# A change to a kernel

A Trainium2 kernel in raw Bass. Each change is traced through the code before it is run; then its result is given, and at the end why.

## The inputs

From the reference program:

~~~python
kernel_name = 'mk_decoder_postln_d1_seqx_r8_d62d4e'
~~~

The reference program's inputs, by name, type and shape:

~~~text
x: float32 [64, 128, 128]
ctx_768: float32 [64, 77, 96]
L0_attn_attention_mask: float32 [4, 128]
L0_attn_rel_embeddings: float32 [64, 128]
L0_attn_Wq: float32 [128, 128]
L0_attn_bq: float32 [128]
L0_attn_Wk: float32 [128, 128]
L0_attn_bk: float32 [128]
L0_attn_Wv: float32 [128, 128]
L0_attn_bv: float32 [128]
L0_attn_Wo: float32 [128, 128]
L0_attn_bo: float32 [128]
L0_attn_ln_scale: float32 [128]
L0_attn_ln_bias: float32 [128]
L0_xattn_W_d2v: float32 [128, 96]
L0_xattn_b_d2v: float32 [128]
L0_xattn_W_img: float32 [128, 128]
L0_xattn_b_img: float32 [128]
L0_xattn_W_txt: float32 [128, 128]
L0_xattn_b_txt: float32 [128]
L0_xattn_W_att0: float32 [64, 128]
L0_xattn_b_att0: float32 [64]
L0_xattn_W_att1: float32 [64, 128]
L0_xattn_b_att1: float32 [64]
L0_xattn_W_f1: float32 [512, 256]
L0_xattn_b_f1: float32 [512]
L0_xattn_W_f2: float32 [128, 512]
L0_xattn_b_f2: float32 [128]
L0_ffn_Wg: float32 [4, 128, 4]
L0_ffn_bg: float32 [4, 4]
L0_ffn_W1: float32 [4, 128, 512]
L0_ffn_b1: float32 [4, 512]
L0_ffn_W2: float32 [4, 512, 128]
L0_ffn_b2: float32 [4, 128]
~~~

## The kernel

This version passes the check below. Parts that the changes do not touch are left out, as marked.

~~~python
import math
from contextlib import ExitStack
import numpy as np
import concourse.bass as bass
from concourse import mybir
F32 = mybir.dt.float32
F16 = mybir.dt.float16
BF16 = mybir.dt.bfloat16
ALU = mybir.AluOpType
ACT = mybir.ActivationFunctionType
AX_X = mybir.AxisListType.X
AX_XY = mybir.AxisListType.XY
RMAX = bass.bass_isa.ReduceOp.max
P = 128
B, S, H = 64, 128, 128
NB = 4
NBLK = B // NB
TOK = NB * S
NH = 16
DH = H // NH
SPAN = 32
MAX_REL = 64
ATT_SCALE = -1.0 / math.sqrt(3.0 * DH)
HG = 4
UNITS = NB * NH // HG
UPB = NH // HG
NG = NH // HG
K3 = 3 * HG * DH
WIN = 2 * S - 1
ROWX = 2 * NG * 2 * NB
RPC = TOK // ROWX
CHUNKS = S // RPC
TILES = 4 * NG
# ... lines 34 to 43 stand in the diff
def by_dve(c):
    return sum(1 for k, f in DVE_CHUNKS if k <= c)
def row_x(kind, g, j, b):
    return ((kind * NG + g) * 2 + j) * NB + b
class Count:
    def __init__(self, sem, per, credit=0):
        self.sem, self.per, self.credit = sem, per, credit
    def at(self, i, n):
        return i * self.per + (n + self.credit)
def position_buckets():
    mid = SPAN // 2
    r = np.arange(-(S - 1), S)
    def bucket(rel):
        size = np.where(np.abs(rel) < mid, mid - 1, np.abs(rel)).astype(np.float64)
        log = np.ceil(np.round(np.log(size / mid) / math.log((MAX_REL - 1) / mid) * (mid - 1), 5)) + mid
        return np.where(size <= mid, size, log * np.sign(rel)).astype(int)
    c2p = np.clip(bucket(r) + SPAN, 0, 2 * SPAN - 1)
    p2c = np.clip(-bucket(-r) + SPAN, 0, 2 * SPAN - 1)
    return c2p, p2c
def runs(column):
    out, at = [], 0
# ... lines 65 to 69 left out
        at = end
    return out
def hold(eng, spare, sem, value):
    eng.wait_ge(sem, value)
    eng.sem_inc(spare, 1)
# ... lines 75 to 83 left out
def attention_stage(nc, held, dr, X):
    with ExitStack() as ctx:
        def sb(name, shape, dt=F32):
            return ctx.enter_context(nc.sbuf_tensor("a_" + name, shape, dt))
        def bank(name, dt=F32):
            return ctx.enter_context(nc.psum_tensor("a_" + name, [P, 512], dt))
        def sem(name):
            return held.enter_context(nc.semaphore("a_" + name))
        Wq, Wk, Wv, Wo = (sb(n, [P, H]) for n in ("Wq", "Wk", "Wv", "Wo"))
        bq, bk = sb("bq", [P, 1]), sb("bk", [P, 1])
        bkS = sb("bkS", [K3, NG])
        bv_all, bo_all, scale_all, bias_all = (sb(n, [P, H]) for n in ("bv_all", "bo_all", "scale_all", "bias_all"))
        ident = sb("ident", [P, P])
        half = sb("half", [P, NB])
        window = sb("window", [P, WIN], F16)
        table = sb("table", [P, NG, 2, 2, P], F16)
        low_rows = sb("low_rows", [P, 1])
        group_mask = sb("group_mask", [P, HG])
        XB = sb("XB", [P, NB, H])
        xT = sb("xT", [P, S, NB])
        QH, QL, KH, KL = (sb(n, [P, TOK], F16) for n in ("QH", "QL", "KH", "KL"))
        QN, KN = (sb(n, [P, NG, S, NB], F16) for n in ("QN", "KN"))
        QS = sb("QS", [P, NG, NB, S], F16)
        KD = sb("KD", [P, NG, HG, NB, S], F16)
        HM = sb("HM", [P, 2, TOK], F16)
# ... lines 109 to 115 stand in the diff
        ET = sb("ET", [P, 3, HG, S])
        rs = sb("rs", [P, 2, NH])
        On = sb("On", [P, 2, H])
        OT = sb("OT", [P, 2, S])
        XO, XL, R = (sb(n, [P, NB, H]) for n in ("XO", "XL", "R"))
        st = sb("st", [P, NB, 6])
        mv = sb("mv", [P, NB, 2])
        rstd = sb("rstd", [P, NB])
        flat = POS[:, :, :, :].rearrange("p f x r -> p (f x r)")
        rel, relT, pos = flat[0:2 * SPAN, 0:H], flat[:, 128:192], flat[:, 192:256]
        WkS = flat[:, 256:640].rearrange("p (g n) -> p g n", g=NG)
        PK = flat[0:K3, 640:896].rearrange("p (g n) -> p g n", g=NG)
        D = flat[0:K3, 896:1152].rearrange("p (g k n) -> p g k n", g=NG, k=2)
        c32 = flat[0:K3, 1152:1160].rearrange("p (k g) -> p k g", k=2)
        rows3 = flat[:, 1160:1172].rearrange("p (a g) -> p a g", a=3)
        col4 = flat[:, 1172:1300].rearrange("p (a n) -> p a n", a=4)
        onecol = flat[:, 1300:1332]
        term = flat[:, 1332:1335]
        flat16 = AB[:, :, :, :, :, :].rearrange("p s k g j b -> p (s k g j b)")
# ... lines 135 to 140 left out
        bG = [bank("G0"), bank("G1")]
        bS = [bank("S0"), bank("S1")]
        bE = [bank("E0"), bank("E1")]
        bO = bank("O")
        bM = bank("M")
        loaded, consts = sem("loaded"), sem("consts")
        tab_ps, tab, built = sem("tab_ps"), sem("tab"), sem("built")
        xb, xT_ps, xT_ok, v_ps, vn_ok, v_ok, kd_ok = (
            Count(sem(n), 1) for n in ("xb", "xT_ps", "xT_ok", "v_ps", "vn_ok", "v_ok", "kd_ok"))
        qk_ps, hi_ok, lo_ok = (Count(sem(n), 2) for n in ("qk_ps", "hi_ok", "lo_ok"))
        qn_in, kn_in = Count(sem("qn_in"), 16 * 3 * NG), Count(sem("kn_in"), 16 * 3 * NG)
        a_ps, hm_ok = Count(sem("a_ps"), TILES), Count(sem("hm_ok"), TILES)
        ab_ok = Count(sem("ab_ok"), TILES, credit=2)
        g_ps = Count(sem("g_ps"), CHUNKS)
        ga_ok = Count(sem("ga_ok"), len(ACT_CHUNKS))
        gd_ok = Count(sem("gd_ok"), len(DVE_CHUNKS))
        s_ps = Count(sem("s_ps"), UNITS)
        t_ok = Count(sem("t_ok"), UNITS, credit=2)
        p_ok = Count(sem("p_ok"), len(EARLY_MAX))
        e_ok = Count(sem("e_ok"), UNITS, credit=3)
# ... lines 161 to 166 stand in the diff
        ot_ok = Count(sem("ot_ok"), NB)
        w_ps = Count(sem("w_ps"), NB, credit=2)
        x_ok = Count(sem("x_ok"), 2)
        r_ok = Count(sem("r_ok"), 1, credit=1)
        link_s = Count(sem("link"), 7, credit=1)
        var_ok = Count(sem("var_ok"), 2)
        rstd_ok = Count(sem("rstd_ok"), 2)
        spare_pool, spare_dve, spare_sp = sem("spare_pool"), sem("spare_dve"), sem("spare_sp")
        block = ctx.enter_context(nc.Block())
        c2p_col, p2c_col = position_buckets()
        loads = [(dr["rel"], rel), (dr["Wk"], Wk[:, :]), (dr["bk"].rearrange("(p a) -> p a", a=1), bk[:, :])]
        loads += [(dr["bk"].rearrange("(g p) -> p g", g=NG), bkS[32 * a:32 * a + 32, :]) for a in range(3)]
        loads += [(dr["bq"].rearrange("(p a) -> p a", a=1), bq[:, :]), (dr["Wq"], Wq[:, :]), (dr["Wv"], Wv[:, :]),
                  (dr["bv"].rearrange("(a n) -> a n", a=1).to_broadcast([P, H]), bv_all[:, :])]
        late = [(dr["x"].rearrange("b s h -> s b h"), X[:, 0:B, :]), (dr["Wo"], Wo[:, :]),
                (dr["bo"].rearrange("(a n) -> a n", a=1).to_broadcast([P, H]), bo_all[:, :]),
                (dr["ln_scale"].rearrange("(a n) -> a n", a=1).to_broadcast([P, H]), scale_all[:, :]),
                (dr["ln_bias"].rearrange("(a n) -> a n", a=1).to_broadcast([P, H]), bias_all[:, :])]
        EARLY, LOADS = 16 * len(loads), 16 * (len(loads) + len(late))
        @block.sync
        def _(sp):
            def stack_queries(i, nxt):
                if nxt:
                    hold(sp, spare_sp, a_ps.sem, a_ps.at(i, TILES))
# ... lines 191 to 214 left out
        def _(pool):
# ... lines 216 to 226 left out
            def spread_keys(i, nxt):
                if nxt:
                    hold(pool, spare_pool, s_ps.sem, s_ps.at(i, UNITS))
# ... lines 230 to 232 left out
                for h in range(HG):
# ... lines 234 to 236 left out
            def values_out(i, nxt):
                if nxt:
                    hold(pool, spare_pool, pv.sem, pv.at(i, UNITS))
                hold(pool, spare_pool, vn_ok.sem, vn_ok.at(i, 1 + nxt))
                pool.tensor_copy(V[:, :, :, 0:DH], VN[:, :, :, :]).then_inc(v_ok.sem, 1)
            n = 2
            def const(ins):
                nonlocal n
                n += 1
                ins.then_inc(consts, 1)
                pool.wait_ge(consts, n)
            identity(pool, ident[:, :], P, consts, 0)
            const(pool.memset(rows3, 1.0))
            const(pool.memset(col4, 0.0))
            const(pool.affine_select(out=rows3, in_=rows3, compare_op=ALU.is_ge, fill=0.0, base=0,
                                     pattern=[[-32, 3], [-DH, HG]], channel_multiplier=1))
            const(pool.affine_select(out=rows3, in_=rows3, compare_op=ALU.is_ge, fill=0.0, base=DH - 1,
                                     pattern=[[32, 3], [DH, HG]], channel_multiplier=-1))
            const(pool.affine_select(out=col4, in_=col4, compare_op=ALU.not_equal, fill=1.0, base=0,
                                     pattern=[[-32, 4], [-1, 32]], channel_multiplier=1))
            const(pool.memset(term, 0.0))
            const(pool.affine_select(out=term[:, 2:3], in_=term[:, 2:3], compare_op=ALU.not_equal, fill=1.0,
                                     base=-(K3 + 1), pattern=[[0, 1]], channel_multiplier=1))
            const(pool.memset(term[32:64, 0:1], -1.0))
            const(pool.memset(term[64:96, 1:2], -1.0))
            const(pool.memset(low_rows[:, :], 0.0))
            const(pool.memset(low_rows[32:64, :], 1.0))
            const(pool.memset(low_rows[96:128, :], 1.0))
            const(pool.memset(PS, 0.0))
# ... lines 266 to 271 stand in the diff
            pool.wait_ge(loaded, LOADS)
            copy_block(0, 0)
            pool.wait_ge(built, BUILT)
            spread_keys(0, 0)
            values_out(0, 0)
            def power(i, n):
                pool.wait_ge(var_ok.sem, var_ok.at(i, n + 1))
                pool.tensor_tensor(rstd[:, :], rstd[:, :], half[:, :], ALU.pow).then_inc(rstd_ok.sem, 1)
            def take_max(i, u):
                hold(pool, spare_pool, t_ok.sem, t_ok.at(i, u + 1))
                pool.tensor_tensor(T[:, u % 3, :, :], T[:, u % 3, :, :],
                                   nm[:, u % 3, :].rearrange("p (h a) -> p h a", a=1).to_broadcast([P, HG, S]),
                                   ALU.subtract).then_inc(p_ok.sem, 1)
            def body(i, first=False, last=False):
                if not last:
                    copy_block(i, 1)
                if not first:
                    power(i - 1, 0)
                for u in range(UNITS):
# ... lines 291 to 305 left out
        def _(pe):
            def transposes(i, nxt):
# ... lines 308 to 310 left out
                for b in range(NB):
                    last = pe.transpose(bM[:, b * S:(b + 1) * S], XB[:, b, :], ident[:, :])
                last.then_inc(xT_ps.sem, 1)
            def project_qk(i, nxt):
                pe.wait_ge(xT_ok.sem, xT_ok.at(i, 1 + nxt))
                pe.matmul(bG[0][:, :], Wq[:, :], xT[:, ::-1, :], start=True, stop=True).then_inc(qk_ps.sem, 1)
                pe.matmul(bG[1][:, :], Wk[:, :], xT[:, :, :], start=True, stop=True).then_inc(qk_ps.sem, 1)
            def project_v(i, nxt):
                for b in range(NB):
                    last = pe.matmul(bM[:, b * S:(b + 1) * S], xT[:, :, b], Wv[:, :], start=True, stop=True)
                last.then_inc(v_ps.sem, 1)
            def bucket_tile(i, nxt, n):
                kind, g, j = n // (2 * NG), n // 2 % NG, n % 2
                if n < 2:
                    pe.wait_ge(lo_ok.sem, lo_ok.at(i, 2 * nxt + n + 1))
                else:
                    pe.wait_ge(ab_ok.sem, ab_ok.at(i, TILES * nxt + n - 1))
                if n == 0:
                    pe.wait_ge(qn_in.sem, qn_in.at(i, qn_in.per * (1 + nxt)))
                if n == 2 * NG:
                    pe.wait_ge(kn_in.sem, kn_in.at(i, kn_in.per * (1 + nxt)))
                pe.matmul(bG[n % 2][:, :], table[:, g, kind, j, :], (QN, KN)[kind][:, g, :, :],
                          start=True, stop=True).then_inc(a_ps.sem, 1)
            def position_chunk(i, nxt, c):
# ... lines 335 to 340 stand in the diff
                    pe.wait_ge(ga_ok.sem, ga_ok.at(i, ga_ok.per * nxt + by_act(c - 2)))
                    pe.wait_ge(gd_ok.sem, gd_ok.at(i, gd_ok.per * nxt + by_dve(c - 2)))
                for r in range(RPC):
                    at = c * RPC + r
                    for f in range(2):
                        last = pe.matmul(banks[f][:, r * ROWX:(r + 1) * ROWX], window[64 * f:64 * f + 64, at:at + S],
                                         AB[64 * f:64 * f + 64, at, :, :, :, :], start=True, stop=True)
                last.then_inc(g_ps.sem, 1)
            def scores(i, u):
                b, g = u // UPB, u % UPB
                pe.wait_ge(t_ok.sem, t_ok.at(i, u - 1))
                dst = bS[u % 2]
                pe.matmul(dst[:, :], QS[0:K3, g, b, :], KD[0:K3, g, :, b, :], start=True, stop=False,
                          skip_group_check=True)
                for h in range(HG):
                    last = pe.matmul(dst[:, h * S:(h + 1) * S], POS[:, h // 2, row_x(0, g, h % 2, b), :], ident[:, :],
                                     start=False, stop=h == HG - 1, is_transpose=True, skip_group_check=True)
# ... lines 358 to 378 stand in the diff
                if b == 0 and not last:
                    pe.wait_ge(vn_ok.sem, vn_ok.at(i, 2))
                if b == 0 and last:
                    pe.wait_ge(r_ok.sem, r_ok.at(i, 0))
                pe.transpose(bM[:, b * S:(b + 1) * S], On[:, b % 2, :], ident[:, :]).then_inc(ot_ps.sem, 1)
            def out_project(i, b):
                pe.wait_ge(ot_ok.sem, ot_ok.at(i, b + 1))
                pe.matmul(bM[:, b * H:(b + 1) * H], OT[:, b % 2, :], Wo[:, :], start=True, stop=True)\
                    .then_inc(w_ps.sem, 1)
            pe.wait_ge(consts, CONSTS)
# ... lines 389 to 394 stand in the diff
            transposes(0, 0)
            pe.wait_ge(tab, 2)
            pe.matmul(bO[:, 64:64 + 2 * SPAN], Wk[:, :], relT, start=True, stop=True)
            for g in range(NG):
                last = pe.matmul(bE[0][0:K3, g * 64:(g + 1) * 64], WkS[:, g, :], relT, start=True, stop=True)
            last.then_inc(tab_ps, 1)
            pe.wait_ge(tab, 5)
            project_qk(0, 0)
            project_v(0, 0)
            pe.wait_ge(tab, TAB)
            for n in range(2 * NG):
                kind, g = n // NG, n % NG
                last = pe.matmul((bS + bE)[n // 2][:, n % 2 * 256:n % 2 * 256 + 256], PS[:, kind, g, :],
                                 table[0:K3, g, kind, :, :], start=True, stop=True)
            last.then_inc(tab_ps, 1)
            pe.wait_ge(built, BUILT)
            for n in range(TILES):
                bucket_tile(0, 0, n)
            for c in range(CHUNKS):
                position_chunk(0, 0, c)
            def body(i, last=False):
                pe.wait_ge(ga_ok.sem, ga_ok.at(i, ga_ok.per))
                pe.wait_ge(gd_ok.sem, gd_ok.at(i, gd_ok.per))
                pe.wait_ge(kd_ok.sem, kd_ok.at(i, 1))
                for u in range(UNITS + TAIL):
                    if u < UNITS:
                        scores(i, u)
                    if 0 <= u - 2 < UNITS:
                        exp_transposes(i, u - 2)
                    if 0 <= u - 4 < UNITS:
                        weighted_values(i, u - 4)
                    if u == 0 and not last:
                        transposes(i, 1)
                    if u == 1 and not last:
                        project_qk(i, 1)
                    if u == 2 and not last:
                        project_v(i, 1)
# ... lines 432 to 441 stand in the diff
            body(0)
            with pe.Fori(1, NBLK - 1) as i:
                body(i)
            body(NBLK - 1, last=True)
        def spread_rows(banks, c, f):
            return (POS[:, f, :, c * RPC:(c + 1) * RPC],
                    banks[c % 2][f][:, :].rearrange("p (r x) -> p x r", x=ROWX))
        @block.scalar
        def _(act):
            def x_columns(i, nxt):
                act.wait_ge(xT_ps.sem, xT_ps.at(i, 1 + nxt))
                act.activation(xT[:, :, :].rearrange("p s b -> p b s"), bM[:, :].rearrange("p (b s) -> p b s", b=NB),
                               ACT.Copy).then_inc(xT_ok.sem, 1)
            def high_half(i, nxt, n):
                act.wait_ge(qk_ps.sem, qk_ps.at(i, 2 * nxt + n + 1))
                if nxt:
                    done = (qn_in, kn_in)[n]
                    act.wait_ge(done.sem, done.at(i, done.per))
                act.activation((QH, KH)[n][:, :], bG[n][:, :], ACT.Identity, bias=(bq, bk)[n][:, :])\
                    .then_inc(hi_ok.sem, 1)
            def high_rows(i, nxt, n):
                act.wait_ge(a_ps.sem, a_ps.at(i, TILES * nxt + n + 1))
                act.wait_ge(ab_ok.sem, ab_ok.at(i, TILES * nxt + n - 1))
                act.activation(HM[:, n % 2, :], bG[n % 2][:, :], ACT.Copy, scale=low_rows[:, :]).then_inc(hm_ok.sem, 1)
            def evacuate(i, nxt, c):
                if (c, 0) in ACT_CHUNKS or (c, 1) in ACT_CHUNKS:
                    act.wait_ge(g_ps.sem, g_ps.at(i, CHUNKS * nxt + c + 1))
                for f in range(2):
                    if (c, f) in ACT_CHUNKS:
                        dst, src = spread_rows((bG, bS), c, f)
                        act.activation(dst, src, ACT.Copy).then_inc(ga_ok.sem, 1)
            def exp_columns(i, w):
                act.wait_ge(et_ps.sem, et_ps.at(i, w + 1))
                act.wait_ge(pv.sem, pv.at(i, w - 2))
                act.activation(ET[:, w % 3, :, :], bE[w % 2][:, :], ACT.Copy).then_inc(et_ok.sem, 1)
            def exponentials(i, u):
                if u in EARLY_MAX:
                    act.wait_ge(p_ok.sem, p_ok.at(i, EARLY_MAX.index(u) + 1))
                else:
                    act.wait_ge(t_ok.sem, t_ok.at(i, u + 1))
                act.wait_ge(et_ps.sem, et_ps.at(i, u - 2))
                if u in EARLY_MAX:
                    act.activation(E[:, u % 3, :, :], T[:, u % 3, :, :], ACT.Exp, scale=-1.0).then_inc(e_ok.sem, 1)
                    return
                for h in range(HG):
# ... lines 487 to 492 stand in the diff
                act.activation(OT[:, b % 2, ::-1], bM[:, b * S:(b + 1) * S], ACT.Copy).then_inc(ot_ok.sem, 1)
            act.wait_ge(consts, CONSTS)
# ... lines 495 to 500 stand in the diff
                high_half(0, 0, n)
            for n in range(TILES):
                high_rows(0, 0, n)
            for c in range(CHUNKS):
                evacuate(0, 0, c)
            def body(i, last=False):
                for u in range(UNITS + TAIL):
                    if u == 0 and not last:
                        x_columns(i, 1)
                    if u == 1 and not last:
                        high_half(i, 1, 0)
                        high_half(i, 1, 1)
                    if 0 <= u - 3 < UNITS:
                        exp_columns(i, u - 3)
# ... lines 515 to 524 stand in the diff
                        for c in (2 * (u - UNITS), 2 * (u - UNITS) + 1):
                            evacuate(i, 1, c)
            body(0)
            with act.Fori(1, NBLK - 1) as i:
                body(i)
            body(NBLK - 1, last=True)
        @block.vector
        def _(dve):
            def low_half(i, nxt, n):
                dve.wait_ge(hi_ok.sem, hi_ok.at(i, 2 * nxt + n + 1))
                if nxt:
                    done = (qn_in, kn_in)[n]
                    dve.wait_ge(done.sem, done.at(i, done.per))
                dve.scalar_tensor_tensor((QL, KL)[n][:, :], bG[n][:, :], (bq, bk)[n][:, :], (QH, KH)[n][:, :],
                                         ALU.add, ALU.subtract).then_inc(lo_ok.sem, 1)
            def values_in(i, nxt):
                dve.wait_ge(v_ps.sem, v_ps.at(i, 1 + nxt))
                if nxt:
                    dve.wait_ge(v_ok.sem, v_ok.at(i, 1))
# ... lines 544 to 547 left out
            def split_rows(i, nxt, n):
                kind, g, j = n // (2 * NG), n // 2 % NG, n % 2
                dve.wait_ge(hm_ok.sem, hm_ok.at(i, TILES * nxt + n + 1))
                if n == 0 and nxt:
                    dve.wait_ge(g_ps.sem, g_ps.at(i, CHUNKS))
                dve.tensor_tensor(AB[:, :, kind, g, j, :], bG[n % 2][:, :].rearrange("p (s b) -> p s b", b=NB),
                                  HM[:, n % 2, :].rearrange("p (s b) -> p s b", b=NB), ALU.subtract)\
                    .then_inc(ab_ok.sem, 1)
            def evacuate(i, nxt, c):
                for f in range(2):
                    if (c, f) in DVE_CHUNKS:
                        dve.wait_ge(g_ps.sem, g_ps.at(i, CHUNKS * nxt + c + 1))
                        dst, src = spread_rows((bG, bS), c, f)
                        dve.tensor_copy(dst, src).then_inc(gd_ok.sem, 1)
            def add_positions(i, u):
                b, g = u // UPB, u % UPB
                hold(dve, spare_dve, s_ps.sem, s_ps.at(i, u + 1))
                hold(dve, spare_dve, e_ok.sem, e_ok.at(i, u - 2))
                for h in range(HG):
                    last = dve.tensor_tensor_reduce(out=T[:, u % 3, h, :], in0=bS[u % 2][:, h * S:(h + 1) * S],
                                                    in1=POS[:, h // 2, row_x(1, g, h % 2, b), :], scale=1.0,
                                                    scalar=3.0e38, op0=ALU.add, op1=ALU.min,
# ... lines 570 to 577 stand in the diff
                dve.tensor_tensor(On[:, b % 2, :].rearrange("p (h d) -> p h d", h=NH), o[:, :, 0:DH],
                                  rs[:, b % 2, :].rearrange("p (h a) -> p h a", a=1).to_broadcast([P, NH, DH]),
                                  ALU.mult).then_inc(on_ok.sem, 1)
            def sums(i, k):
                if k:
                    dve.wait_ge(link_s.sem, link_s.at(i, 4))
                else:
                    dve.wait_ge(r_ok.sem, r_ok.at(i, 1))
                for b in range(NB):
                    last = dve.bn_stats(st[:, b, :], R[:, b, :])
                last.then_inc(link_s.sem, 1)
            def variances(i, k):
                n = 4 * k
                hold(dve, spare_dve, link_s.sem, link_s.at(i, n + 1))
                for b in range(NB):
                    last = dve.bn_aggr(mv[:, b, :], st[:, b, :])
                last.then_inc(link_s.sem, 1)
                dve.wait_ge(link_s.sem, link_s.at(i, n + 2))
                dve.tensor_scalar(rstd[:, :], mv[:, :, 1], (1e-7, 1e-5)[k], None, ALU.add).then_inc(var_ok.sem, 1)
# ... lines 597 to 637 left out
            dve.sem_inc(t_ok.sem, t_ok.credit)
            dve.sem_inc(ab_ok.sem, ab_ok.credit)
            dve.sem_inc(on_ok.sem, on_ok.credit)
            dve.sem_inc(r_ok.sem, r_ok.credit)
            dve.sem_inc(link_s.sem, link_s.credit)
            dve.wait_ge(consts, CONSTS)
# ... lines 644 to 648 left out
            step(dve.tensor_copy(relT, bO[:, 0:2 * SPAN]))
            dve.wait_ge(tab_ps, 2)
            dve.tensor_scalar(pos, bO[:, 64:64 + 2 * SPAN], bk[:, :], None, ALU.add)
            for g in range(NG):
                last = dve.tensor_scalar(PK[:, g, :], bE[0][0:K3, g * 64:(g + 1) * 64], bkS[:, g:g + 1], None, ALU.add)
# ... lines 654 to 688 left out
            assert n == TAB
# ... lines 690 to 697 left out
            for m in range(4):
                last = dve.tensor_scalar(bh[K3:P, m, :], (bS + bE)[m][K3:P, :], term[K3:P, 2:3], None, ALU.mult)
            last.then_inc(built, 1)
            dve.wait_ge(built, 3)
            for m in range(4):
                kind, g = m // 2, m % 2 * 2
                last = dve.tensor_tensor(table[K3:P, g:g + 2, kind, :, :].rearrange("p g j n -> p g (j n)"),
                                         (bS + bE)[m][K3:P, :].rearrange("p (g n) -> p g n", g=2),
                                         bh[K3:P, m, :].rearrange("p (g n) -> p g n", g=2), ALU.subtract)
            last.then_inc(built, 1)
            for k in range(2):
                low_half(0, 0, k)
            values_in(0, 0)
            dve.wait_ge(built, BUILT)
            for k in range(TILES):
                split_rows(0, 0, k)
            for c in range(CHUNKS):
                evacuate(0, 0, c)
            def body(i, first=False, last=False):
# ... lines 717 to 724 stand in the diff
                    if u == 2 and not last:
                        values_in(i, 1)
                    if u in NORM_STEPS and not first:
                        norm_step(i - 1, NORM_STEPS.index(u))
                    for k in range(2 * (u - 6), 2 * (u - 6) + 2):
                        if 0 <= k < TILES and not last:
                            split_rows(i, 1, k)
                    if u >= UNITS and not last:
                        for c in (2 * (u - UNITS), 2 * (u - UNITS) + 1):
                            evacuate(i, 1, c)
                    if u == UNITS + TAIL - 1:
                        output_sum(i)
            body(0, first=True)
            with dve.Fori(1, NBLK - 1) as i:
                body(i)
            body(NBLK - 1, last=True)
            for k in range(len(NORM_STEPS)):
                norm_step(NBLK - 1, k)
# ... lines 743 to 757 left out
OC = FFN // P
EMB_SCALE = 1.0 / math.sqrt(H)
QUANT = ("d2v", "img", "txt", "att0", "att1", "f1", "f2")
def cross_attention_stage(nc, held, dr, X, CUR, SH):
    used = []
    with ExitStack() as ctx:
        def sb(name, shape, dt=F32):
            return ctx.enter_context(nc.sbuf_tensor("b_" + name, shape, dt))
        def bank(name, dt=F32):
            return ctx.enter_context(nc.psum_tensor("b_" + name, [P, 2048 // mybir.dt.size(dt)], dt))
        def sem(name):
            used.append(ctx.enter_context(nc.semaphore("b_" + name)))
            return used[-1]
# ... lines 771 to 797 left out
        ident = sb("ident", [P, P])
# ... lines 799 to 809 left out
        FU = sb("FU", [P, 4, NB, S])
        T = sb("T", [P, 4, NB, CTX])
        A = sb("A", [P, 4, NB, CTX])
        AT = sb("AT", [P, 4, NB, S])
# ... lines 814 to 816 left out
        QF = IMG[:, :, :].rearrange("p b d -> p (b d)").bitcast(BF16)[:, 0:B * S].rearrange("p (b s) -> p b s", b=B)
# ... lines 818 to 844 left out
        with nc.Block() as block:
# ... lines 846 to 854 left out
            def _(pool):
                identity(pool, ident[:, :], P, consts, 0)
# ... lines 857 to 859 left out
                pool.tensor_copy(identb[:, :], ident[:, :]).then_inc(consts, 1)
# ... lines 861 to 905 left out
            def _(act):
                for t, (name, c, k) in enumerate(tiles):
# ... lines 908 to 911 left out
                    if m < P:
                        act.activation(QT[name][0:n, 0, m:2 * m], src, ACT.Copy)
                    act.activation(dst, src, ACT.Copy).then_inc(w_cp, 1)
        def amax(block, q, src, w=None, more=()):
# ... lines 916 to 921 left out
            def _(dve):
# ... lines 923 to 933 left out
                dve.sem_inc(red, 1)
# ... lines 935 to 939 left out
        def linear_pass(tag, q, src, src_rows, width, transposed, weight, dst):
            r_ok, q_ok, t_ps, t_ok, m_ps, m_ok = (sem(tag + n) for n in ("r_ok", "q_ok", "t_ps", "t_ok", "m_ps", "m_ok"))
            cols = NB * width
            with nc.Block() as block:
# ... lines 944 to 989 left out
                def _(act):
                    jw = QUANT.index(weight)
                    def columns(n):
# ... lines 993 to 995 left out
                        act.activation(qT[0:width, n % 4, 0:CB4].rearrange("p (b c) -> p b c", b=NB),
                                       bk[n % 4][0:width, 0:NB * PITCH // 2].bitcast(BF16)
                                       .rearrange("p (b c) -> p b c", b=NB)[:, :, 0:CTX],
                                       ACT.Copy).then_inc(t_ok, 1)
# ... lines 1000 to 1088 left out
        r_ok, q_ok, t_ps, t_ok, f_ps, f_ok = (Count(sem("t_" + n), 4) for n in
                                              ("r_ok", "q_ok", "t_ps", "t_ok", "f_ps", "f_ok"))
        kk, s_ps, mx_ok, su_ok, e_ok, sm_ok, ri_ok, a_ok, at_ps, at_ok, v_ps, u_ok = (
            Count(sem("t_" + n), 8) for n in ("kk", "s_ps", "mx_ok", "su_ok", "e_ok", "sm_ok", "ri_ok", "a_ok",
                                              "at_ps", "at_ok", "v_ps", "u_ok"))
        with nc.Block() as block:
# ... lines 1095 to 1148 left out
            def _(pe):
# ... lines 1150 to 1152 left out
                with pe.Fori(0, NBLK // 4) as i:
                    for j in range(4):
                        pe.wait_ge(q_ok.sem, q_ok.at(i, j + 1))
                        for b in range(NB):
                            last = pe.transpose(bk[j][:, b * S // 2:(b + 1) * S // 2].bitcast(BF16),
                                                qb[:, j, b * S:(b + 1) * S], identb[:, :])
# ... lines 1159 to 1163 left out
                    for l in range(2):
# ... lines 1165 to 1176 left out
                        for j in range(4):
# ... lines 1178 to 1183 left out
                            for b in range(NB):
                                last = pe.transpose(bk[4 + j][0:CTX, b * S:(b + 1) * S], T[:, j, b, :], ident[:, :])
                            last.then_inc(at_ps.sem, 1)
                        for j in range(4):
# ... lines 1188 to 1190 left out
                            for b in range(NB):
                                last = pe.matmul(bk[j][:, b * S:(b + 1) * S],
# ... lines 1193 to 1195 left out
            def _(act):
                with act.Fori(0, NBLK // 4) as i:
                    for j in range(4):
                        act.wait_ge(t_ps.sem, t_ps.at(i, j + 1))
                        act.activation(qT[:, j, :], bk[j][:, 0:TOK // 2].bitcast(BF16), ACT.Copy).then_inc(t_ok.sem, 1)
# ... lines 1201 to 1204 left out
                    for l in range(2):
# ... lines 1206 to 1209 left out
                        for j in range(4):
                            n = 4 * l + j + 1
                            act.wait_ge(at_ps.sem, at_ps.at(i, n))
                            act.activation(AT[0:CTX, j, :, :].rearrange("p b s -> p (b s)"), bk[4 + j][0:CTX, :],
                                           ACT.Copy).then_inc(at_ok.sem, 1)
# ... lines 1215 to 1227 left out
        def hidden(pe, blk, oc, dst):
            at = slice(blk * NB, (blk + 1) * NB) if isinstance(blk, int) else bass.ds(blk * NB, NB)
            pe.matmul(dst, QT["f1"][:, 0, oc * P:(oc + 1) * P], QF[:, at, :], start=True, stop=False)
            return pe.matmul(dst, QT["f1"][:, 1, oc * P:(oc + 1) * P],
                             qavg[:, at].rearrange("p (b a) -> p b a", a=1)
                             .to_broadcast([P, NB, S]), start=False, stop=True)
# ... lines 1234 to 1298 left out
        h_ps, hr_ok, q_ok = (Count(sem("y_" + n), 2 * OC, credit=c) for n, c in
                             (("h_ps", 0), ("hr_ok", OC), ("q_ok", 0)))
        y_ps, st_ok, mv_ok, var_ok, rstd_ok, nb_ok, n_ok, xf_ok = (
            Count(sem("y_" + n), 2) for n in ("y_ps", "st_ok", "mv_ok", "var_ok", "rstd_ok", "nb_ok", "n_ok", "xf_ok"))
        t_ps, t_ok, xw_ok, s_ok = (Count(sem("y_" + n), 2, credit=2) for n in ("t_ps", "t_ok", "xw_ok", "s_ok"))
# ... lines 1304 to 1307 left out
        with nc.Block() as block:
# ... lines 1309 to 1323 left out
            def _(pe):
# ... lines 1325 to 1329 left out
                pe.sem_inc(t_ps.sem, t_ps.credit)
                hidden_chunks(0, 0)
                with pe.Fori(0, NBLK // 2) as i:
                    for j in range(2):
                        pe.wait_ge(q_ok.sem, q_ok.at(i, (j + 1) * OC))
                        for t in range(NB):
                            for oc in range(OC):
                                last = pe.matmul(bk[4 + j][:, t * H:(t + 1) * H], QH[:, j, oc, t * S:(t + 1) * S],
# ... lines 1338 to 1340 left out
                    for j in range(2):
                        pe.wait_ge(t_ok.sem, t_ok.at(i, j - 1))
                        pe.wait_ge(n_ok.sem, n_ok.at(i, j + 1))
                        for t in range(NB):
                            last = pe.transpose(bk[6 + j][:, t * S:(t + 1) * S], R[:, j, t, :], ident[:, :])
                        last.then_inc(t_ps.sem, 1)
            @block.scalar
            def _(act):
# ... lines 1349 to 1354 left out
                act.sem_inc(t_ok.sem, t_ok.credit)
                act.sem_inc(hr_ok.sem, hr_ok.credit)
                act.wait_ge(folded, 2)
                relus(0, 0)
                with act.Fori(0, NBLK // 2) as i:
# ... lines 1360 to 1366 left out
                    for j in range(2):
                        act.wait_ge(t_ps.sem, t_ps.at(i, j + 1))
                        act.activation(CUR[:, bass.ds((i * 2 + j) * TOK, TOK)], bk[6 + j][:, :], ACT.Copy)\
                            .then_inc(t_ok.sem, 1)
            @block.vector
            def _(dve):
                dve.tensor_tensor(hscale[:, :], sc[:, 5:6], qi[:, 5:6], ALU.mult).then_inc(folded, 1)
                dve.tensor_scalar(hbias[:, :], bf1[:, :], qi[:, 5:6], None, ALU.mult).then_inc(folded, 1)
                dve.sem_inc(s_ok.sem, s_ok.credit)
                dve.sem_inc(xw_ok.sem, xw_ok.credit)
# ... lines 1377 to 1411 left out
def experts_stage(nc, held, dr, CUR, SH):
    with ExitStack() as ctx:
        def sb(name, shape, dt=F32):
            return ctx.enter_context(nc.sbuf_tensor("c_" + name, shape, dt))
        def bank(name, dt=F32):
            return ctx.enter_context(nc.psum_tensor("c_" + name, [P, 2048 // mybir.dt.size(dt)], dt))
        def sem(name):
            return held.enter_context(nc.semaphore("c_" + name))
# ... lines 1420 to 1427 left out
        ident = sb("ident", [P, P])
# ... lines 1429 to 1445 left out
        bG = bank("G")
# ... lines 1447 to 1453 left out
        with nc.Block() as block:
# ... lines 1455 to 1460 left out
            def _(pool):
                identity(pool, ident[:, :], P, consts, 0)
# ... lines 1463 to 1469 left out
            def _(dve):
# ... lines 1471 to 1474 left out
                for stage in range(3):
                    for full, hi, lo, dims in parts:
# ... lines 1477 to 1480 left out
                        elif stage == 1:
                            ins = dve.tensor_copy(h, f)
                        else:
                            ins = dve.tensor_tensor(l, f, h, ALU.subtract)
# ... lines 1485 to 1490 left out
        def pairs(name, credit=0):
            return Count(sem(name), 2, credit)
        def groups(name, credit=0):
            return Count(sem(name), GROUPS, credit)
        def chunks(name, credit=0):
            return Count(sem(name), GROUPS * OC, credit)
        ch_ok, cl_ok, g_ps, d_ok, ex_ok, cw_ok, ct_ps, ct_ok = (
            pairs(n) for n in ("ch_ok", "cl_ok", "g_ps", "d_ok", "ex_ok", "cw_ok", "ct_ps", "ct_ok"))
        rows_in, b_in = Count(sem("rows_in"), 32), Count(sem("b_in"), 2 * 16 * EXPERTS)
        y_ps, p_ok, y_ok = groups("y_ps", credit=1), groups("p_ok", credit=2), groups("y_ok", credit=GROUPS)
        h_ps, hf_ok, hh_ok, hl_ok = (chunks(n, c) for n, c in (("h_ps", 0), ("hf_ok", 0), ("hh_ok", 4), ("hl_ok", 4)))
        route = Count(sem("route"), 2 * 10)
# ... lines 1503 to 1529 left out
        def gate(pe, n, m):
# ... lines 1531 to 1533 left out
            for t in range(NB):
                dst, tok = bG[:, t * EXPERTS:(t + 1) * EXPERTS], slice(t * P, (t + 1) * P)
# ... lines 1536 to 1539 left out
        def gate_rows(pe, n, m):
            pe.wait_ge(cw_ok.sem, cw_ok.at(n, m + 1))
            pe.transpose(bG[0:NB * EXPERTS, 0:P], CWN[:, :, :].rearrange("p t e -> p (t e)"), ident[:, :])\
                .then_inc(ct_ps.sem, 1)
        with nc.Block() as block:
            @block.tensor
            def _(pe):
                pe.sem_inc(y_ps.sem, y_ps.credit)
# ... lines 1548 to 1561 left out
            def high_half(act, n, m):
# ... lines 1563 to 1565 left out
                act.activation(Ch[:, m % 2, :], CUR[:, tokens(n, m)], ACT.Copy).then_inc(ch_ok.sem, 1)
# ... lines 1567 to 1576 left out
            def gate_rows_copy(act, n, m):
# ... lines 1578 to 1580 left out
                act.activation(CWR[:, m % 2, :], bG[0:NB * EXPERTS, 0:P], ACT.Copy, scale=1.0 / WSCALE)\
                    .then_inc(ct_ok.sem, 1)
            @block.scalar
            def _(act):
                act.sem_inc(hh_ok.sem, hh_ok.credit)
# ... lines 1586 to 1627 left out
            def _(dve):
                dve.sem_inc(hl_ok.sem, hl_ok.credit)
                dve.sem_inc(p_ok.sem, p_ok.credit)
                dve.sem_inc(y_ok.sem, y_ok.credit)
                def col(t):
                    return t.rearrange("p (t a) -> p t a", a=1).to_broadcast([P, NB, EXPERTS])
                def routing(n, m, part):
# ... lines 1635 to 1642 left out
                    if part == 0:
                        dve.wait_ge(g_ps.sem, g_ps.at(n, m + 1))
                        link(dve.scalar_tensor_tensor(
                            LG[:, :, :], bG[:, 0:NB * EXPERTS].rearrange("p (t e) -> p t e", t=NB), 1.0 / WSCALE,
# ... lines 1647 to 1702 left out
def output_stage(nc, held, X, CUR, out):
    with ExitStack() as ctx:
        def sb(name, shape, dt=F32):
            return ctx.enter_context(nc.sbuf_tensor("d_" + name, shape, dt))
        def sem(name):
            return held.enter_context(nc.semaphore("d_" + name))
        ident = sb("ident", [P, P])
        half = sb("half", [P, NB])
        CB = sb("CB", [P, DEPTH, TOK])
        O = sb("O", [P, DEPTH, NB, H])
# ... lines 1713 to 1717 left out
        cb_ok, t_ps, st_ok, mv_ok, var_ok, rstd_ok, nb_ok, n_ok = (
            Count(sem(n), DEPTH, c) for n, c in (("cb_ok", 0), ("t_ps", DEPTH), ("st_ok", 0), ("mv_ok", 0),
                                                 ("var_ok", 0), ("rstd_ok", 0), ("nb_ok", 0), ("n_ok", DEPTH)))
        stored = [Count(sem(f"stored{j}"), 16, 16) for j in range(DEPTH)]
        out_rows = out.rearrange("b s h -> s b h")
        with nc.Block() as block:
            @block.gpsimd
            def _(pool):
                identity(pool, ident[:, :], P, consts, 0)
# ... lines 1727 to 1744 left out
            def _(pe):
                pe.wait_ge(consts, 3)
                pe.sem_inc(t_ps.sem, t_ps.credit)
                with pe.Fori(0, NBLK // DEPTH) as i:
                    for j in range(DEPTH):
                        pe.wait_ge(n_ok.sem, n_ok.at(i, j + 1 - DEPTH))
                        pe.matmul(bT[j][:, :], ident[:, :], X[:, bass.ds((i * DEPTH + j) * NB, NB), :],
                                  start=True, stop=False, skip_group_check=True)
                        pe.wait_ge(cb_ok.sem, cb_ok.at(i, j + 1))
                        for t in range(NB):
                            last = pe.matmul(bT[j][:, t * S:(t + 1) * S], CB[:, j, t * S:(t + 1) * S], ident[:, :],
# ... lines 1756 to 1758 left out
            def _(dve):
                def sums(i, j):
                    dve.wait_ge(t_ps.sem, t_ps.at(i, j + 1))
                    for t in range(NB):
                        last = dve.bn_stats(st[:, j, t, :], bT[j][:, t * S:(t + 1) * S])
# ... lines 1764 to 1774 left out
                dve.sem_inc(n_ok.sem, n_ok.credit)
# ... lines 1776 to 1782 left out
            def _(act):
                with act.Fori(0, NBLK // DEPTH) as i:
                    for j in range(DEPTH):
                        act.wait_ge(nb_ok.sem, nb_ok.at(i, j + 1))
                        act.wait_ge(stored[j].sem, stored[j].at(i, 0))
                        for t in range(NB):
                            last = act.activation(O[:, j, t, :], bT[j][:, t * S:(t + 1) * S], ACT.Identity,
# ... lines 1790 to 1792 left out
            def _(sp):
                for j in range(DEPTH):
                    sp.sem_inc(stored[j].sem, stored[j].credit)
                with sp.Fori(0, NBLK // DEPTH) as i:
                    for j in range(DEPTH):
                        sp.wait_ge(n_ok.sem, n_ok.at(i, j + 1))
                        sp.dma_start(out_rows[:, bass.ds((i * DEPTH + j) * NB, NB), :], O[:, j, :, :])\
# ... lines 1800 to 1802 left out
def build(nc, a, out):
# ... lines 1804 to 1807 left out
    with ExitStack() as ctx:
        X = ctx.enter_context(nc.sbuf_tensor("X", [P, B, H], F32))
        attention_stage(nc, ctx, dr, X)
        CUR = ctx.enter_context(nc.sbuf_tensor("CUR", [P, B * S], F32))
# ... lines 1812 to 1815 left out
def kernel(**inputs):
# ... lines 1817 to 1827 left out
    out = nc.dram_tensor("out", (B, S, H), _mybir.dt.float32, kind="ExternalOutput").ap()
# ... lines 1829 to 1831 left out
~~~

## The check

Each version is built for the chip and then run in the instruction-level simulator with its race detector on. The run must end, and the outputs must be finite and agree with the reference within bounds. A version can fail by a data race, a semaphore race, a deadlock, NaN or inf, wrong values, a read of memory that it has not written, or a refusal by the build. The simulator fills memory that was never written with NaN and refuses most reads of bytes that still belong to an earlier tile.

## Change 1, to the kernel above

~~~diff
--- before.py
+++ after.py
@@ -34,10 +34,12 @@
 TAIL = CHUNKS // 2
 NORM_STEPS = (2, 3, 4, 5, 6, 7, 9)
 C2P_MID, P2C_MID = 47, 17
-CONSTS, TAB, BUILT = 20, 10, 4
+CONSTS, TAB, BUILT = 21, 10, 4
 DVE_CHUNKS = tuple((c, 1) for c in range(1, CHUNKS))
 ACT_CHUNKS = tuple((c, f) for c in range(CHUNKS) for f in range(2) if (c, f) not in DVE_CHUNKS)
 EARLY_MAX = range(6, 14)
+VCOLS = 32
+OUT_ROWS, OUT_NORM, OUT_COLS = (14, 15, 18, 20), (15, 16, 18, 20), (16, 17, 19, 21)
 HALVES = ((0, 0), (0, 1), (1, 0))
 def by_act(c):
     return sum(1 for k, f in ACT_CHUNKS if k <= c)
@@ -109,7 +111,8 @@
         AB = sb("AB", [P, S, 2, NG, 2, NB], F16)
         POS = sb("POS", [P, 2, ROWX, S])
         VN = sb("VN", [P, NB, NH, DH])
-        V = sb("V", [P, NB, NH, DH + 1])
+        V = sb("V", [P, NB, NH, VCOLS])
+        OC = sb("OC", [P, 2, UPB, S])
         T = sb("T", [P, 3, HG, S])
         nm = sb("nm", [P, 3, HG])
         E = sb("E", [P, 3, HG, S])
@@ -161,6 +164,8 @@
         et_ps = Count(sem("et_ps"), UNITS, credit=3)
         et_ok = Count(sem("et_ok"), UNITS, credit=2)
         pv = Count(sem("pv"), UNITS, credit=3)
+        oc_ok = Count(sem("oc_ok"), NB, credit=1)
+        oc_ps = Count(sem("oc_ps"), NB, credit=2)
         rs_ok = Count(sem("rs_ok"), NB)
         on_ok = Count(sem("on_ok"), NB, credit=1)
         ot_ps = Count(sem("ot_ps"), NB, credit=2)
@@ -266,6 +271,7 @@
             const(pool.memset(table[96:128, :, :, :, :], 0.0))
             const(pool.memset(QN[96:128, :, :, :], 1.0))
             const(pool.memset(KN[96:128, :, :, :], 1.0))
+            const(pool.memset(V[:, :, :, :], 0.0))
             const(pool.memset(V[:, :, :, DH:DH + 1], 1.0))
             const(pool.memset(half[:, :], -0.5))
             assert n == CONSTS
@@ -335,6 +341,8 @@
                 banks = (bG, bS)[c % 2]
                 if c == 0:
                     pe.wait_ge(ab_ok.sem, ab_ok.at(i, TILES * (1 + nxt)))
+                if c == 0 and nxt:
+                    pe.wait_ge(on_ok.sem, on_ok.at(i, 2))
                 if c == 1 and nxt:
                     pe.wait_ge(t_ok.sem, t_ok.at(i, UNITS))
                 if c >= 2:
@@ -358,21 +366,32 @@
                 last.then_inc(s_ps.sem, 1)
             def exp_transposes(i, w):
                 pe.wait_ge(e_ok.sem, e_ok.at(i, w + 1))
-                pe.wait_ge(et_ok.sem, et_ok.at(i, w - 1))
+                if w < 2:
+                    pe.wait_ge(on_ok.sem, on_ok.at(i, 0))
+                else:
+                    pe.wait_ge(et_ok.sem, et_ok.at(i, w - 1))
                 for h in range(HG):
                     last = pe.transpose(bE[w % 2][:, h * S:(h + 1) * S], E[:, w % 3, h, :], ident[:, :])
                 last.then_inc(et_ps.sem, 1)
+            def out_rows(i, b, last):
+                pe.wait_ge(oc_ok.sem, oc_ok.at(i, b + 1))
+                if b >= 2:
+                    pe.wait_ge(et_ok.sem, et_ok.at(i, UNITS - 3 + b))
+                elif not last:
+                    pe.wait_ge(ab_ok.sem, ab_ok.at(i, 2 * TILES - 1 + b))
+                for g in range(UPB):
+                    last = pe.transpose((bG + bE)[b][:, g * S:(g + 1) * S], OC[:, b % 2, g, :], ident[:, :])
+                last.then_inc(oc_ps.sem, 1)
             def weighted_values(i, w):
                 b, g = w // UPB, w % UPB
                 pe.wait_ge(et_ok.sem, et_ok.at(i, w + 1))
                 if g == 0:
-                    pe.wait_ge(on_ok.sem, on_ok.at(i, b))
+                    pe.wait_ge(oc_ok.sem, oc_ok.at(i, b))
                     if b == 0:
                         pe.wait_ge(v_ok.sem, v_ok.at(i, 1))
                 for h in range(HG):
-                    at = (g * HG + h) * (DH + 1)
-                    last = pe.matmul(bO[:, at:at + DH + 1], ET[:, w % 3, h, :], V[:, b, g * HG + h, :],
-                                     start=True, stop=True)
+                    last = pe.matmul(bO[VCOLS * h:VCOLS * (h + 1), g * S:(g + 1) * S], V[:, b, g * HG + h, :],
+                                     ET[:, w % 3, h, :], start=True, stop=True)
                 last.then_inc(pv.sem, 1)
             def out_transpose(i, b, last):
                 pe.wait_ge(on_ok.sem, on_ok.at(i, b + 1))
@@ -389,6 +408,7 @@
             pe.wait_ge(loaded, LOADS)
             pe.sem_inc(et_ps.sem, et_ps.credit)
             pe.sem_inc(pv.sem, pv.credit)
+            pe.sem_inc(oc_ps.sem, oc_ps.credit)
             pe.sem_inc(ot_ps.sem, ot_ps.credit)
             pe.sem_inc(w_ps.sem, w_ps.credit)
             pe.transpose(bO[:, 0:2 * SPAN], rel, ident[0:2 * SPAN, 0:2 * SPAN]).then_inc(tab_ps, 1)
@@ -432,10 +452,12 @@
                     for n in range(2 * (u - 6), 2 * (u - 6) + 2):
                         if 0 <= n < TILES and not last:
                             bucket_tile(i, 1, n)
-                    if u >= 8 and (u - 8) % UPB == 0:
-                        out_transpose(i, (u - 8) // UPB, last)
-                    if u >= 9 and (u - 9) % UPB == 0:
-                        out_project(i, (u - 9) // UPB)
+                    if u in OUT_ROWS:
+                        out_rows(i, OUT_ROWS.index(u), last)
+                    if u in OUT_COLS:
+                        out_transpose(i, OUT_COLS.index(u), last)
+                    if u - 1 in OUT_COLS:
+                        out_project(i, OUT_COLS.index(u - 1))
                     if u >= UNITS and not last:
                         for c in (2 * (u - UNITS), 2 * (u - UNITS) + 1):
                             position_chunk(i, 1, c)
@@ -487,6 +509,10 @@
                     last = act.activation(E[:, u % 3, h, :], T[:, u % 3, h, :], ACT.Exp, bias=nm[:, u % 3, h:h + 1],
                                           scale=-1.0)
                 last.then_inc(e_ok.sem, 1)
+            def unit_columns(i, b):
+                act.wait_ge(pv.sem, pv.at(i, UPB * (b + 1)))
+                act.wait_ge(oc_ps.sem, oc_ps.at(i, b - 1))
+                act.activation(OC[:, b % 2, :, :].rearrange("p g s -> p (g s)"), bO[:, :], ACT.Copy).then_inc(oc_ok.sem, 1)
             def out_columns(i, b):
                 act.wait_ge(ot_ps.sem, ot_ps.at(i, b + 1))
                 act.wait_ge(w_ps.sem, w_ps.at(i, b - 1))
@@ -495,6 +521,7 @@
             act.wait_ge(loaded, LOADS)
             act.sem_inc(e_ok.sem, e_ok.credit)
             act.sem_inc(et_ok.sem, et_ok.credit)
+            act.sem_inc(oc_ok.sem, oc_ok.credit)
             x_columns(0, 0)
             act.wait_ge(tab, 5)
             for n in range(2):
@@ -515,10 +542,12 @@
                     for n in range(2 * (u - 6), 2 * (u - 6) + 2):
                         if 0 <= n < TILES and not last:
                             high_rows(i, 1, n)
+                    if u >= 7 and (u - 7) % UPB == 0 and u < 7 + UNITS:
+                        unit_columns(i, (u - 7) // UPB)
                     if u < UNITS:
                         exponentials(i, u)
-                    if u >= 8 and (u - 8) % UPB == 0:
-                        out_columns(i, (u - 8) // UPB)
+                    if u in OUT_COLS:
+                        out_columns(i, OUT_COLS.index(u))
                     if u >= UNITS and not last:
                         if u == UNITS:
                             act.wait_ge(t_ok.sem, t_ok.at(i, UNITS))
@@ -570,8 +599,8 @@
                                                     accum_out=nm[:, u % 3, h:h + 1])
                 last.then_inc(t_ok.sem, 1)
             def softmax_outputs(i, b):
-                dve.wait_ge(pv.sem, pv.at(i, UPB * (b + 1)))
-                o = bO[:, 0:NH * (DH + 1)].rearrange("p (h e) -> p h e", h=NH)
+                dve.wait_ge(oc_ps.sem, oc_ps.at(i, b + 1))
+                o = (bG + bE)[b][:, :].rearrange("p (h e) -> p h e", h=NH)
                 dve.reciprocal(rs[:, b % 2, :], o[:, :, DH]).then_inc(rs_ok.sem, 1)
                 dve.wait_ge(rs_ok.sem, rs_ok.at(i, b + 1))
                 dve.wait_ge(ot_ps.sem, ot_ps.at(i, b - 1))
@@ -717,8 +746,9 @@
                 for u in range(UNITS + TAIL):
                     if u < UNITS:
                         add_positions(i, u)
-                    if u >= 7 and (u - 7) % UPB == 0 and (u - 7) // UPB < NB:
-                        softmax_outputs(i, (u - 7) // UPB)
+                    for b in range(NB):
+                        if u == OUT_NORM[b]:
+                            softmax_outputs(i, b)
                     if u == 1 and not last:
                         low_half(i, 1, 0)
                         low_half(i, 1, 1)
~~~

### Trace

1. The diff, hunk by hunk.
   - Constants: CONSTS 20 to 21, VCOLS = 32, and OUT_ROWS, OUT_NORM and OUT_COLS, which hold loop positions u.
   - Buffers: V widened from 9 to 32 columns; new OC [P, 2, 4, 128] fp32.
   - Semaphores: oc_ok (credit 1) and oc_ps (credit 2).
   - Pool: one more memset on V.
   - PE: position_chunk c == 0 also waits on_ok. exp_transposes changes its wait for w < 2. out_rows is new and writes bG/bE. weighted_values writes bO in four partition quadrants. There is a credit for oc_ps, and a new order of out_rows, out_transpose and out_project.
   - ACT: unit_columns copies bO to OC. There is a credit for oc_ok, and out_columns moves to OUT_COLS.
   - DVE: softmax_outputs reads (bG + bE)[b] at OUT_NORM.

2. Sizes. RPC = 512/64 = 8, CHUNKS = 16, TAIL = 8, UNITS = 16, UPB = 4, TILES = 16, so u runs 0..23. V grows from 2304 to 8192 bytes and OC adds 4096. The printed tensors with X come to about 204,150 bytes against about 212,800 usable, which leaves over 8 KiB before padding. It fits. The local name OC hides the module constant only inside attention_stage.

3. Constants. One `const(...)` is added and CONSTS rises by one. V is zeroed, then column DH is set to 1, with `pool.wait_ge(consts, n)` between them. values_out fills 0:DH. All 32 columns have a writer before PE reads them.

4. Operands of weighted_values. lhsT = V[:, b, head, :] is [128 keys, 32] and rhs = ET[:, w % 3, h, :] is [128 keys, 128 queries]. The output is bO[32h:32h+32, 128g:128g+128]. Starts 0/32/64/96 are legal column tiles by the Trainium skill's TensorE page. Each matmul is a complete group, and a start clears bits rather than data, so earlier g columns survive. After four units all 128 x 512 words are written before unit_columns reads them.

5. Layout. The transpose of OC[:, b % 2, g, :] gives [query, 32h + e] at column 128g, so head g*4+h starts at 32*(4g+h). `"p (h e) -> p h e", h=NH` gives e = 32 and DH picks the sum. The values are right.

6. Is bO reused safely? weighted_values at g == 0 waits oc_ok.at(i, b) = 4i+b+1, meaning unit_columns b-1 is done. For i = 0, b = 0 the credit of 1 meets it. OC slot b % 2: unit_columns waits oc_ps.at(i, b-1) = 4i+b+1, meaning out_rows b-2 is done. Both close.

7. Is bG free for out_rows 0 and 1 at u = 14, 15? The waits are ab_ok.at(i, 31) and at(i, 32), the splits of tiles 14 (bG[0]) and 15 (bG[1]). In the last body the ga_ok/gd_ok waits at its head cover the earlier readers. Before chunk 0 rewrites both, `on_ok.at(i, 2)` = 4i+3 needs softmax 0 and 1 done. Closed.

8. Is bE free? out_rows 2 waits et_ok.at(i, 15), the copy of w = 14 (bE[0]); out_rows 3 waits at(i, 16), w = 15 (bE[1]). In the next block w < 2 waits on_ok.at(i, 0) = 4i+1, all four softmaxes of the previous block. Closed.

9. Deadlock? Unit_columns 2 on ACT at u = 15 needs pv 12 (PE u = 15) and out_rows 0 (PE u = 14). PE u = 16 then needs oc_ok for b = 2, which follows. out_rows 0 needs split 14, which DVE issues at u = 13. PE chunk 0 at u = 16 needs DVE softmax 1 at u = 16, which needs out_rows 1 from PE u = 15. No cycle appears.

10. Bank bM at the tail. The PE loop has, in this order, `if u in OUT_COLS: out_transpose(...)` and `if u - 1 in OUT_COLS: out_project(...)`, with OUT_COLS = (16, 17, 19, 21). By hand:
    - u = 16: transpose 0
    - u = 17: transpose 1, then project 0
    - u = 18: project 1
    - u = 19: transpose 2
    - u = 20: project 2
    - u = 21: transpose 3
    - u = 22: project 3

    The removed schedule had transposes at 8, 12, 16, 20 and projects at 9, 13, 17, 21, so each project, with its ot_ok wait, came before the next transpose. Only the pair 0/1 loses this.

11. Does anything else order PE's transpose 1 after ACT's out_columns(0), which reads bM[:, 0:128]? Between transpose 0 and transpose 1, PE waits at most ab_ok, on_ok.at(i, 2) and t_ok in chunks 0 and 1. At u = 17 it waits e_ok 16, et_ok 14 (exp_columns(13), issued on ACT before out_columns(0)) and on_ok 2. The ga_ok wait of chunk 2 comes later in the same trip. DVE's softmax 1 waits oc_ps, rs_ok and ot_ps, never ot_ok. Nothing orders the pair.

12. The next pair is tighter. Transpose 1 increments ot_ps and releases out_columns(1): `act.wait_ge(ot_ps.sem, ot_ps.at(i, b + 1))`, with w_ps.at(i, 0) = 4i+2 already met by the previous block or the credit. ACT then reads bM[:, 128:256]. PE goes straight to out_project(0), whose only wait is ot_ok.at(i, 1), long since reachable, and writes bM[:, 0:128]. Are disjoint columns enough? bM is one 2 KiB bank and both accesses cover all four quadrants. The Trainium skill's PSUM page says a TensorE write and a ScalarE read in one bank and quadrant collide even at disjoint columns, and that hardware does not arbitrate. The question stays open against the kernel: neither access waits for the other.

13. For later b: project 1 (u = 18) waits ot_ok 2 and precedes transpose 2, so out_columns(1) is over. The same holds for 2 and 3. The lines of output_sum are left out; the last project at u = 22 still precedes u = 23.

14. Weighing. Layout, initialisation, space and the bG/bE/bO handoffs close. The bM bank is written by PE and read by ACT with no order at u = 17, in every block, and the release through ot_ps makes the two nearly simultaneous. The values would probably still be right where no collision is modelled, so the only doubt is whether the detector works by bank. The forecast is a PSUM bank conflict, first met in block 0.

Verdict before the run: it fails with a data race (chance of passing: 12 in 100).

### Result

The version failed with a data race.

~~~text
PsumBankConflict: PSUM bank conflict (core 0): PE WRITE(a_M) and the earlier Activation READ(a_M) both use PSUM bank 7, partitions 0-31, and nothing orders them: the earlier instruction is Activation instruction #113 and engine PE is only synchronized with Activation instructions through #112.
Prior Instruction I-2867 : ACT Activation wait:S[a_w_ps]>=1 out=[dt.float32@a_OT_set+127:[[256, 128], [-1, 128]]] in=[dt.float32@a_M_set:[[512, 128], [1, 128]], 0, 1, 0] func=ActivationFunctionType.Copy  update:S[a_ot_ok]++1
Current Instruction I-1165 :  PE Matmult wait:S[a_on_ok]>=3 out=[dt.float32@a_M_set+128:[[512, 128], [1, 128]]] in=[dt.float32@a_ident_set:[[128, 128], [1, 128]], dt.float32@a_On_set+128:[[256, 128], [1, 128]]] start_tensor_calc=True stop_tensor_calc=True is_transpose=True tile_size=(128, 128) tile_position=(0, 0)  update:S[a_ot_ps]++1
~~~

## Trying a fix

Steps 10 and 11 found this fault. The PE write `a_M_set+128`, waiting `a_on_ok` >= 3, is transpose 1 of block 0; Activation #113, waiting `a_w_ps` >= 1, is `out_columns(0)`. PE has synchronized only through #112, so project 0's `ot_ok` wait must precede transpose 1.

~~~diff
--- before.py
+++ after.py
@@ -455,8 +455,8 @@
                     if u in OUT_ROWS:
                         out_rows(i, OUT_ROWS.index(u), last)
+                    if u - 1 in OUT_COLS:
+                        out_project(i, OUT_COLS.index(u - 1))
                     if u in OUT_COLS:
                         out_transpose(i, OUT_COLS.index(u), last)
-                    if u - 1 in OUT_COLS:
-                        out_project(i, OUT_COLS.index(u - 1))
                     if u >= UNITS and not last:
                         for c in (2 * (u - UNITS), 2 * (u - UNITS) + 1):
~~~

At u = 17, project 0 now waits for `out_columns(0)`; transpose 1 follows, and only then can `out_columns(1)` read `bM`. Thus project 0 also precedes that read, closing step 12's pair. ACT reaches `out_columns(0)` at u = 16 without needing PE's u = 17, so no cycle appears. Counts and space are unchanged. A later fault in the new bank handoffs or left-out lines is the remaining risk. Chance of passing: 81 in 100.

The patched version passed the check.

The pass confirms that issuing each due project before the next transpose orders the bM accesses the check refused; the patched version was not run on a chip. It cures the fault and keeps all of the change. It gives up only the chance for PE to start transpose 1 before `out_columns(0)` ends. An ot_ok wait in `out_transpose` alone would leave step 12's pair unordered.

## Why change 1 failed

The rule that decides the case is in the Trainium skill's PSUM page: two engines that access one bank and quadrant at the same time collide, and hardware does not arbitrate. By that page, a chip would report an error and could return wrong data when the accesses overlap (not run). Before the change, transposes at 8, 12, 16, 20 and projects at 9, 13, 17, 21 put each project's ot_ok wait before the next transpose.

The trace in hindsight. The forecast was right, by the right cause. Steps 10 and 11 decided it, by running the loop order by hand and finding the pair that was reported. The result settles the doubt of step 14, "whether the detector works by bank": it does, since disjoint columns of one bank were refused. The second pair, in step 12, is not in the message. The patched version does not have it, because project 0 is issued before transpose 1. Step 13 set the last project, at u = 22, before the printed call of output_sum at u = 23; what output_sum waits for is in left-out lines, and the verdict did not rest on it.

To carry over. When a change moves the trips of a software-pipelined loop closer together, list the new order of issue on each engine and check that, where two engines use the same PSUM bank and quadrant, the wait that orders them still comes before the later access, even when the columns differ.
